# A change to a kernel

A Trainium2 kernel in raw Bass. Each change is traced through the code before it is run; then its result is given, and at the end why.

## The inputs

From the reference program:

~~~python
kernel_name = 'mk_xattn_ffn_d2_seqx_r4_3a98b7'
~~~

The reference program's inputs, by name, type and shape:

~~~text
x: float32 [4, 512, 512]
ctx_2048: float32 [4, 512, 512]
mask_BxS2_bk0: bool [4, 512]
L0_ffn_gate_w: float32 [1408, 512]
L0_ffn_up_w: float32 [1408, 512]
L0_ffn_down_w: float32 [512, 1408]
L0_ffn_gate_s: float32 [1408]
L0_ffn_up_s: float32 [1408]
L0_ffn_down_s: float32 [512]
L1_ffn_w_gate: float32 [2048, 512]
L1_ffn_w_up: float32 [2048, 512]
L1_ffn_w_down: float32 [512, 2048]
~~~

## The kernel

This version passes the check below. Parts that the changes do not touch are left out, as marked.

~~~python
import concourse.bass as bass
from concourse import mybir
from contextlib import ExitStack
T, D, B, S2 = 2048, 512, 4, 512
I0, I1 = 1408, 2048
P = 128
NT = T // P
TPB = NT // B
KD = D // P
C0, C1 = I0 // P, I1 // P
FP8_MAX, ACT_FLOOR, W_FLOOR = 448.0, 1e-4, 1e-6
Q_EPS, LN_EPS = 1e-5, 1e-5
ROUND_INT = 1.5 * 2.0 ** 23
ROUND_E4M3 = 1.5 * 2.0 ** 20
E4M3_LEAST = 2.0 ** -6
EXPONENT = 0x7F800000
MASKED = -1e30
ISQ_D, ISQ_I1 = float(D) ** -0.5, float(I1) ** -0.5
SM_SCALE = float(D) ** -0.5
def fused_blocks(nc, x, ctx_t, ctx_n, mask, gate_t, up_t, down_t, gate_s, up_s, down_s,
                 wg_t, wu_t, wd_t, had512, had128, eye, half, out):
    fp32, bf16, fp16 = mybir.dt.float32, mybir.dt.bfloat16, mybir.dt.float16
    i32, u8 = mybir.dt.int32, mybir.dt.uint8
    ALU = mybir.AluOpType
    ACT = mybir.ActivationFunctionType
    AX = mybir.AxisListType
    RMAX, RADD = bass.bass_isa.ReduceOp.max, bass.bass_isa.ReduceOp.add
    with ExitStack() as ctx:
        def sb(name, shape, dt=fp32):
            return ctx.enter_context(nc.sbuf_tensor(name, shape, dt))
        def sem(name):
            return ctx.enter_context(nc.semaphore(name))
        X = sb("X", [P, NT, D])
# ... lines 34 to 50 left out
        valid = sb("valid", [P, B])
        wabs = sb("wabs", [P, 3, NT])
        wsum = sb("wsum", [P, 3])
        wtot = sb("wtot", [P, 3])
# ... lines 55 to 62 left out
        KB = 256
        arena = sb("arena", [P, 161 * KB])
        def cut(kb, words, dt=fp32):
            a = arena[:, int(kb * KB):int(kb * KB) + words]
            return a if dt == fp32 else a.bitcast(dt)
# ... lines 68 to 84 left out
        hl = cut(93, 2816, fp16).rearrange("p (c m) -> p c m", c=C0)
        xhT = cut(104, 1024, fp16).rearrange("p (k m) -> p k m", k=KD)
        xlT = cut(108, 1024, fp16).rearrange("p (k m) -> p k m", k=KD)
        b_xn = [cut(112 + 2 * t, 512) for t in range(4)]
        b_sil = [cut(120 + 2 * u, 512) for u in range(2)]
        b_h = [cut(124 + 2 * u, 512) for u in range(2)]
# ... lines 91 to 102 left out
        HA = [cut(82 + 8 * u, 2048) for u in range(2)]
        HB = cut(98, 2048)
        HC = [cut(106 + 8 * u, 2048) for u in range(2)]
        hT = cut(122, 2048).rearrange("p (c m) -> p c m", c=C1)
        Y = cut(130, 2048)
# ... lines 108 to 121 left out
        ps = ctx.enter_context(nc.psum_tensor("ps", [P, 8, 512], fp32))
        def bank(i):
            return ps[:, i, :]
        def bank4(i):
            return ps[:, i, :].rearrange("p (k m) -> p k m", k=4)
        x_in = [sem(f"x_in{e}") for e in range(B)]
        cT_in, const_in, row_in, had_in = [sem(f"cT_in{e}") for e in range(B)], sem("const_in"), sem("row_in"), sem("had_in")
        w0_in, c_round, c_pround = sem("w0_in"), sem("c_round"), sem("c_pool_round")
        w1a_in = [sem("w1a_in0"), sem("w1a_in1")]
        w1a_done = sem("w1a_done")
# ... lines 132 to 137 left out
        for g in "abcd":
            st_step[g], st_rstd[g] = sem(g + "_stat"), sem(g + "_rstd")
        a_xn_r, a_smalls, a_v_r, a_round, a_xdq_r, a_tp, a_xT_r, a_mm, a_add = (
            sem("a_" + n) for n in ("xn_ready", "smalls", "v_ready", "rounding", "xdq_ready", "transposed", "xT_ready", "product", "added"))
        b_xn_r, b_tp, b_xh_r, b_xl_r, b_gu, b_sil_r, b_h_r, b_hh_r, b_hl_r, b_dn, b_scaled, b_add = (
            sem("b_" + n) for n in ("xn_ready", "transposed", "xh_ready", "xl_ready", "gate_up", "silu", "hidden", "hid_hi", "hid_lo", "down", "scaled", "added"))
        ctx2_in = sem("ctx2_in")
        c_xn_r, c_tp, c_xT_r, c_sc, c_neg, c_p_r, c_ptp, c_pT_r, c_ro, c_norm, c_add = (
            sem("c_" + n) for n in ("xn_ready", "transposed", "xT_ready", "scores", "neg_max", "probs", "probs_transposed", "pT_ready", "readout", "norm", "added"))
        d_xn_r, d_tp, d_xh_r, d_xl_r, d_f, d_fsm, d_fr, d_q_r, d_qtp, d_qT_r, d_gu, d_sil_r, d_h_r = (
            sem("d_" + n) for n in ("xn_ready", "transposed", "xh_ready", "xl_ready", "fwht", "front_smalls", "front_rounded", "q_ready", "q_transposed", "qT_ready", "gate_up", "silu", "hidden"))
# ... lines 149 to 154 left out
        def tile_of(t, j):
            return t[:, bass.ds(j, 1), :].rearrange("p a d -> p (a d)")
        def wait(eng, s, v):
            if not isinstance(v, int) or v > 0:
                eng.wait_ge(s, v)
        def tiles(eng, body, lead, lag):
            first = lag + 2 + lag % 2
            end = NT - lead - (NT - lead) % 2
            for k in range(-lead, first):
                body(k, k % 2)
            with eng.Fori(first // 2, end // 2) as pair:
                for u in range(2):
                    body(2 * pair + u, u)
            for k in range(end, NT + lag):
                body(k, k % 2)
        def blocks(t, e):
            return t[:, e, :, :].rearrange("p k (n m) -> p (k n) m", m=P)
        def flat(t, e):
            return t[:, e, :, :].rearrange("p k m -> p (k m)")
        def spread(t, e):
            return t[:, e, :].unsqueeze(2).to_broadcast([P, 16, P])
        def on(j):
            return not isinstance(j, int) or 0 <= j < NT
        block = ctx.enter_context(nc.Block())
        w1_src = [w.rearrange("(k p) i -> p k i", p=P) for w in (wg_t, wu_t)] + [wd_t.rearrange("(c p) n -> p c n", p=P)]
        def w1_chunk(n):
            if n < 8:
                return w1_src[n // 4][:, n % 4, :]
            return w1_src[2][:, 4 * (n - 8):4 * (n - 8) + 4, :]
        @block.sync
        def _(sp):
            for e in range(B):
                sp.dma_start(ctxT[:, e, :, :], ctx_t[e].rearrange("(k p) m -> p k m", p=P)).then_inc(cT_in[e], 16)
                sp.dma_start(X[:, TPB * e:TPB * e + TPB, :], x_v[:, TPB * e:TPB * e + TPB, :]).then_inc(x_in[e], 16)
                if e == 0:
                    for dst, src in ((I32[:, :], eye), (mhalf[:, :], half)):
# ... lines 191 to 193 left out
            for dst, src in ((gs[:, :], gate_s), (us[:, :], up_s), (ds_row[:, :], down_s), (cut(156, 512).bitcast(i32)[0:1, :], mask)):
                sp.dma_start(dst, src).then_inc(row_in, 16)
            def w1a_load(k):
                if k >= 2:
                    sp.wait_ge(w1a_done, 3 * (k - 1))
                for i in range(2):
                    sp.dma_start(w1a[k % 2][:, i, :], w1_src[i][:, k // 4, D * (k % 4):D * (k % 4) + D]).then_inc(w1a_in[k % 2], 16)
                sp.dma_start(w1a[k % 2][:, 2, :], w1_src[2][:, k, :]).then_inc(w1a_in[k % 2], 16)
            for k in range(NT):
                w1a_load(k)
            sp.wait_ge(a_add, NT)
            sp.wait_ge(bc_sb, 2)
            for n in range(12):
                if n >= 2:
                    sp.wait_ge(w1_done, n - 1)
                elif n == 0:
                    sp.wait_ge(w1a_done, 3 * NT)
                sp.dma_start(w1raw[n % 2], w1_chunk(n)).then_inc(w1_in[n % 2], 16)
            sp.wait_ge(w1_done, 12)
            for e in range(B):
                if e == 1:
                    sp.wait_ge(b_add, NT)
                if e:
                    sp.wait_ge(ctx2_in, 32 * e)
                for t, src in enumerate((ctx_t, ctx_n)):
                    sp.dma_start(ctxs[:, B - 1 - e, t, :, :], src[e].rearrange("(k p) m -> p k m", p=P)).then_inc(ctx2_in, 16)
            for j in range(0, NT, TPB):
                sp.wait_ge(d_add, j + TPB)
                sp.dma_start(out_v[:, j:j + TPB, :], X[:, j:j + TPB, :]).then_inc(out_done, 16)
            sp.wait_ge(out_done, 16 * B)
        @block.gpsimd
        def _(pool):
            def root(g, j, u):
                pool.wait_ge(st_step[g], 4 * j + 4)
                nc.gpsimd.tensor_tensor(rstd[:, u, :], ve[:, u, :], mhalf[:, :], ALU.pow).then_inc(st_rstd[g], 1)
            def maxima(e):
                pool.wait_ge(c_amax, e + 1)
                nc.gpsimd.partition_all_reduce(cmxa[:, e, :], cmx[:, e, :], P, RMAX).then_inc(c_all, 1)
            def context_rounding(e, step):
                n = 3 * (e - 1)
                if step == 0:
                    pool.wait_ge(wdq_r, e)
                    pool.wait_ge(c_step, 7 * e + 7)
                    nc.gpsimd.tensor_tensor(flat(wdq, e), flat(wdq, e), flat(ctxT, e), ALU.add).then_inc(c_pround, 1)
                elif step == 1:
                    pool.wait_ge(c_pround, 2 * e - 1)
                    nc.gpsimd.tensor_tensor(flat(wdq, e), flat(wdq, e), flat(ctxT, e), ALU.subtract).then_inc(c_pround, 1)
                else:
                    pool.wait_ge(c_pround, 2 * e)
                    nc.gpsimd.tensor_tensor(blocks(wdq, e), blocks(wdq, e), spread(csd, e), ALU.mult).then_inc(wdq_r, 1)
            pool.wait_ge(const_in, 32)
            maxima(0)
            for j in range(NT):
                if 3 <= j < B + 2:
                    maxima(j - 2)
                root("a", j, j % 2)
                if j == 3:
                    for dst, src in ((gW, gate_t.rearrange("(k p) i -> p k i", p=P)), (uW, up_t.rearrange("(k p) i -> p k i", p=P)),
                                     (dW, down_t.rearrange("(c p) n -> p c n", p=P))):
                        pool.dma_start(dst, src).then_inc(w0_in, 16)
                if 3 <= j < 12:
                    context_rounding((j - 3) // 3 + 1, (j - 3) % 3)
            pool.wait_ge(prep, 1)
            nc.gpsimd.partition_all_reduce(wtot[:, :], wsum[:, :], P, RADD).then_inc(prep, 1)
            tiles(pool, lambda k, u: on(k) and root("b", k, u), 0, 0)
            tiles(pool, lambda k, u: on(k) and root("c", k, u), 0, 0)
            def butterfly(j, u, s):
                src, dst = (HA[u], HB, HA[u], HB)[s], (HB, HA[u], HB, HC[u])[s]
                if s == 0:
                    pool.wait_ge(d_h_r, 4 * j + 4)
                wait(pool, d_bf, 4 * j + s)
                wait(pool, d_bfs, 4 * j + s)
                if s == 3:
                    wait(pool, d_htp, 4 * j - 4)
                a, b = (t.rearrange("p (a t w) -> p a t w", t=2, w=P << s) for t in (src, dst))
                nc.gpsimd.tensor_tensor(b[:, :, 1, :], a[:, :, 0, :], a[:, :, 1, :], ALU.subtract).then_inc(d_bfs, 1)
            def d_body(k, u):
                if on(k - 1):
                    butterfly(k - 1, 1 - u, 0)
                if on(k + 2):
                    root("d", k + 2, u)
                if on(k - 1):
                    for s in range(1, 4):
                        butterfly(k - 1, 1 - u, s)
            tiles(pool, d_body, 2, 1)
        def bf_bank(i):
            return ps[:, i, :].bitcast(bf16).rearrange("p (c m) -> p c m", c=8)
        qT_bank = ps[:, 4, 0:256].bitcast(bf16).rearrange("p (k m) -> p k m", k=KD)
        def used(c, n):
            return n - 1 if c >= 2 else (n, n - 2)[c]
        @block.scalar
        def _(act):
            def a_body(k, u):
                if on(k + 1):
                    w = 1 - u
                    act.wait_ge(a_smalls, 5 * (k + 1) + 5)
                    wait(act, a_round, 4 * k)
                    for b in range(KD):
                        nc.scalar.activation(a_v[w][:, b * P:b * P + P], a_xn[w][:, b * P:b * P + P], ACT.Copy,
                                             scale=a_sm[:, w, 3, b:b + 1]).then_inc(a_v_r, 1)
                if on(k):
                    act.wait_ge(a_round, 4 * k + 4)
                    wait(act, a_tp, k - 1)
                    for b in range(KD):
                        nc.scalar.activation(a_xdq[u][:, b * P:b * P + P], a_q[u][:, b * P:b * P + P], ACT.Copy,
                                             scale=a_sm[:, u, 4, b:b + 1]).then_inc(a_xdq_r, 1)
                    act.wait_ge(a_tp, k + 1)
                    wait(act, a_mm, k - 1)
                    nc.scalar.activation(a_xT[u], bank4(u), ACT.Copy).then_inc(a_xT_r, 1)
                    act.wait_ge(w1a_in[u], 48 * (k // 2) + 48 if isinstance(k, int) else 24 * (k - u) + 48)
                    for i in range(3):
                        nc.scalar.activation(w1a[u][:, i, :], w1a[u][:, i, :], ACT.Abs,
                                             accum_out=wabs[:, i, bass.ds(k, 1)]).then_inc(w1a_done, 1)
            tiles(act, a_body, 1, 0)
            def b_evac(g, t):
                act.wait_ge(b_tp, 4 * g + t + 1)
                if t == 0:
                    wait(act, b_gu, C0 * g)
                nc.scalar.activation(xhT[:, :, t * P:t * P + P], bank4(4 + t % 2), ACT.Copy).then_inc(b_xh_r, 1)
            def b_high(g, c):
                act.wait_ge(b_h_r, C0 * g + c + 1)
                if c == 0:
                    wait(act, b_dn, 4 * g)
                nc.scalar.activation(hh[:, c, :], b_h[c % 2], ACT.Copy).then_inc(b_hh_r, 1)
            def b_group(g, last):
                for c in range(C0):
                    n = C0 * g + c
                    act.wait_ge(b_gu, n + 1)
                    wait(act, b_h_r, used(c, n))
                    nc.scalar.activation(b_sil[c % 2], bank(2 * (c % 2)), ACT.Silu, scale=gs[:, c:c + 1]).then_inc(b_sil_r, 1)
                    if c >= 1:
                        b_high(g, c - 1)
                b_high(g, C0 - 1)
                if not last:
                    for t in range(4):
                        b_evac(g + 1, t)
            act.wait_ge(a_add, NT)
            act.wait_ge(row_in, 64)
            for t in range(4):
                b_evac(0, t)
            b_group(0, False)
            with act.Fori(1, 3) as g:
                b_group(g, False)
            b_group(3, True)
            def c_body(k, u):
                w = 1 - u
                if on(k + 1):
                    act.wait_ge(c_tp, k + 2)
                    wait(act, c_sc, k)
                    nc.scalar.activation(c_xT[w], bank4(w), ACT.Copy).then_inc(c_xT_r, 1)
                if on(k - 1):
                    act.wait_ge(c_ptp, k)
                    wait(act, c_ro, k - 2)
                    nc.scalar.activation(c_pT[w], bank4(4 + w), ACT.Copy).then_inc(c_pT_r, 1)
                if on(k):
                    act.wait_ge(c_neg, 2 * k + 2)
                    wait(act, c_ptp, k - 1)
                    wait(act, c_norm, 2 * k - 2)
                    nc.scalar.activation(c_p[u], bank(2 + u), ACT.Exp, bias=c_sm[:, u, 1:2], scale=SM_SCALE,
                                         accum_out=c_sm[:, u, 2:3]).then_inc(c_p_r, 1)
            act.wait_ge(b_add, NT)
            act.wait_ge(w1_done, 12)
            tiles(act, c_body, 1, 1)
            def d_silu(k, u, n):
                i = 4 * k + n
                act.wait_ge(d_gu, i + 1)
                wait(act, d_h_r, i - 1)
                nc.scalar.activation(d_sil[n % 2], bank(2 * (n % 2)), ACT.Silu, scale=f_sm[:, u, 4:5]).then_inc(d_sil_r, 1)
            def d_body(k, u):
                w = 1 - u
                front, mid, back, out_part = on(k + 1), on(k), on(k - 2), on(k - 3)
                if front:
                    act.wait_ge(d_tp, k + 2)
                    wait(act, d_f, k + 1)
                    nc.scalar.activation(d_xh, bank4(4), ACT.Copy).then_inc(d_xh_r, 1)
                if mid:
                    d_silu(k, u, 0)
                if out_part:
                    for n in range(2):
                        act.wait_ge(d_yqtp, 2 * (k - 3) + n + 1)
                        if n == 0:
# ... lines 375 to 378 left out
                if back:
                    for n in range(4):
                        act.wait_ge(d_htp, 4 * (k - 2) + n + 1)
                        if n == 0:
                            wait(act, d_y, 4 * (k - 2))
                        nc.scalar.activation(hT[:, 4 * n:4 * n + 4, :], bank4(6 + n % 2), ACT.Copy).then_inc(d_hT_r, 1)
                if mid:
                    d_silu(k, u, 2)
# ... lines 387 to 402 left out
                if back:
# ... lines 404 to 406 left out
                    for i in range(2):
                        nc.scalar.activation(yr[:, 1024 * i:1024 * i + 1024], Y[:, 1024 * i:1024 * i + 1024], ACT.Copy,
                                             bias=ROUND_INT, scale=y_sm[:, u, 7:8]).then_inc(d_yr, 1)
            act.wait_ge(c_add, NT)
            tiles(act, d_body, 1, 3)
        @block.vector
        def _(dve):
            V = nc.vector
            def stats(g, j, u):
                s = st_step[g]
                wait(dve, s, 4 * j - 4)
                wait(dve, st_rstd[g], j - 1)
                V.bn_stats(bn[:, u, :], tile_of(X, j)).then_inc(s, 1)
                dve.wait_ge(s, 4 * j + 1)
                V.memset(carrier[:, u:u + 1], 0.0).then_inc(s, 1)
                V.bn_aggr(mv[:, u, :], bn[:, u, :]).then_inc(s, 1)
                dve.wait_ge(s, 4 * j + 3)
                V.tensor_scalar(ve[:, u, :], mv[:, u, 1:2], LN_EPS, None, ALU.add).then_inc(s, 1)
            def norm(g, j, u, dst, ready):
                dve.wait_ge(st_rstd[g], j + 1)
                V.tensor_scalar(dst, tile_of(X, j), mv[:, u, 0:1], rstd[:, u, :], ALU.subtract, ALU.mult).then_inc(ready, 1)
            dve.wait_ge(const_in, 32)
            V.tensor_copy(I16[:, :], I32[:, :]).then_inc(eye16, 1)
            def context_scales(e):
                n = 7 * e
                dve.wait_ge(cT_in[e], 16)
                V.tensor_reduce(cmx[:, e, :], blocks(ctxT, e), AX.X, ALU.max, apply_absolute_value=True).then_inc(c_amax, 1)
                dve.wait_ge(c_all, e + 1)
                V.tensor_scalar(csafe[:, e, :], cmxa[:, e, :], W_FLOOR, None, ALU.max).then_inc(c_step, 1)
                dve.wait_ge(c_step, n + 1)
                V.reciprocal(cinv[:, e, :], csafe[:, e, :]).then_inc(c_step, 1)
                V.tensor_scalar(csd[:, e, :], csafe[:, e, :], 1.0 / FP8_MAX, None, ALU.mult).then_inc(c_step, 1)
                dve.wait_ge(c_step, n + 3)
                V.tensor_scalar(cinv[:, e, :], cinv[:, e, :], FP8_MAX, None, ALU.mult).then_inc(c_step, 1)
            def context_grid(e):
                n = 7 * e + 4
                dve.wait_ge(c_step, n)
                V.tensor_tensor(blocks(wdq, e), blocks(ctxT, e), spread(cinv, e), ALU.mult).then_inc(c_step, 1)
                dve.wait_ge(c_step, n + 1)
                grid = flat(ctxT, e)
                V.tensor_scalar(grid.bitcast(i32), flat(wdq, e).bitcast(i32), EXPONENT, None, ALU.bitwise_and).then_inc(c_step, 1)
                dve.wait_ge(c_step, n + 2)
                V.tensor_scalar(grid, grid, E4M3_LEAST, ROUND_E4M3, ALU.max, ALU.mult).then_inc(c_step, 1)
# ... lines 450 to 453 left out
            dve.wait_ge(c_round, 1)
            V.tensor_tensor(flat(wdq, 0), flat(wdq, 0), flat(ctxT, 0), ALU.subtract).then_inc(c_round, 1)
            dve.wait_ge(c_round, 2)
            V.tensor_tensor(blocks(wdq, 0), blocks(wdq, 0), spread(csd, 0), ALU.mult).then_inc(wdq_r, 1)
# ... lines 458 to 463 left out
                dve.wait_ge(a_smalls, n + 1)
                V.tensor_scalar(safe, a, ACT_FLOOR, None, ALU.max).then_inc(a_smalls, 1)
                dve.wait_ge(a_smalls, n + 2)
                V.reciprocal(inv, safe).then_inc(a_smalls, 1)
                V.tensor_scalar(back, safe, 1.0 / FP8_MAX, None, ALU.mult).then_inc(a_smalls, 1)
                dve.wait_ge(a_smalls, n + 4)
                V.tensor_scalar(to8, inv, FP8_MAX, None, ALU.mult).then_inc(a_smalls, 1)
            def a_rounding(j, u):
                n = 4 * j
                dve.wait_ge(a_v_r, 4 * j + 4)
                wait(dve, a_round, n)
                V.tensor_scalar(a_pow.bitcast(i32), a_v[u].bitcast(i32), EXPONENT, None, ALU.bitwise_and).then_inc(a_round, 1)
                dve.wait_ge(a_round, n + 1)
                V.tensor_scalar(a_grid, a_pow, E4M3_LEAST, ROUND_E4M3, ALU.max, ALU.mult).then_inc(a_round, 1)
                dve.wait_ge(a_round, n + 2)
                V.tensor_tensor(a_t, a_v[u], a_grid, ALU.add).then_inc(a_round, 1)
                dve.wait_ge(a_round, n + 3)
                wait(dve, a_xdq_r, 4 * j - 4)
                V.tensor_tensor(a_q[u], a_t, a_grid, ALU.subtract).then_inc(a_round, 1)
            def a_body(k, u):
                w = 1 - u
                if isinstance(k, int) and 1 <= k < B:
                    context_scales(k)
                    context_grid(k)
                if isinstance(k, int) and 1 < k <= B:
                    dve.wait_ge(x_in[k - 1], 16)
                if on(k + 2):
                    stats("a", k + 2, u)
                if on(k):
                    a_rounding(k, u)
                if on(k + 1):
                    wait(dve, a_v_r, 4 * k)
                    wait(dve, a_xdq_r, 4 * k)
                    norm("a", k + 1, w, a_xn[w], a_xn_r)
                    a_scales(k + 1, w)
                if on(k - 2):
                    dve.wait_ge(a_mm, k - 1)
                    V.tensor_tensor(tile_of(X, k - 2), tile_of(X, k - 2), bank(2 + u), ALU.add).then_inc(a_add, 1)
            dve.wait_ge(x_in[0], 16)
            tiles(dve, a_body, 2, 2)
            V.memset(one_f[:, :], 1.0).then_inc(prep0, 1)
            V.memset(one_bf[:, :], 1.0).then_inc(prep0, 1)
            dve.wait_ge(row_in, 64)
            V.tensor_reduce(vrow[:, :], mrow[:, :].rearrange("p (e m) -> p e m", e=B), AX.X, ALU.max).then_inc(prep0, 1)
            V.tensor_scalar(mbias[:, :], mrow[:, :], 1.0, -MASKED, ALU.subtract, ALU.mult).then_inc(prep0, 1)
            dve.wait_ge(bc_ps, 1)
            V.tensor_copy(ds_bc[:, :], bank(7)).then_inc(bc_sb, 1)
            V.tensor_copy(valid[:, :], bank(6)[:, 0:B]).then_inc(bc_sb, 1)
            dve.wait_ge(w1a_done, 3 * NT)
            V.tensor_reduce(wsum[:, :], wabs[:, :, :], AX.X, ALU.add).then_inc(prep, 1)
            dve.wait_ge(prep, 2)
            V.tensor_scalar(wscale[:, :], wtot[:, :], 1.0 / (D * I1), Q_EPS, ALU.mult, ALU.max).then_inc(prep, 1)
            dve.wait_ge(prep, 3)
            V.tensor_scalar(thr[:, :], wscale[:, :], 0.5, None, ALU.mult).then_inc(prep, 1)
            V.tensor_scalar(nthr[:, :], wscale[:, :], -0.5, None, ALU.mult).then_inc(prep, 1)
            def b_stats(g, t):
                stats("b", 4 * g + t, t % 2)
            def b_norm(g, t):
                wait(dve, b_tp, 4 * g + t - 3)
                norm("b", 4 * g + t, t % 2, b_xn[t], b_xn_r)
            def b_low(g, t):
                j = 4 * g + t
                dve.wait_ge(b_xh_r, j + 1)
                V.tensor_tensor(xlT[:, :, t * P:t * P + P], bank4(4 + t % 2), xhT[:, :, t * P:t * P + P],
                                ALU.subtract).then_inc(b_xl_r, 1)
            def h_low(g, c):
                dve.wait_ge(b_hh_r, C0 * g + c + 1)
                if c == 0:
                    wait(dve, b_dn, 4 * g)
                V.tensor_tensor(hl[:, c, :], b_h[c % 2], hh[:, c, :], ALU.subtract).then_inc(b_hl_r, 1)
            def round_weights(n, u, i):
                dve.wait_ge(w1_in[u], (n - u) * 8 + 16)
                wait(dve, w1_done, n - 1)
                V.tensor_scalar(b_mark[u], w1raw[u], nthr[:, bass.ds(i, 1)], None, ALU.is_lt).then_inc(w1_mark, 1)
                dve.wait_ge(w1_mark, n + 1)
                V.scalar_tensor_tensor(W1[:, bass.ds(n, 1), :].rearrange("p a w -> p (a w)"), w1raw[u], thr[:, bass.ds(i, 1)],
                                       b_mark[u], ALU.is_gt, ALU.subtract).then_inc(w1_done, 1)
            def b_group(g, last):
                for c in range(C0):
                    n = C0 * g + c
                    dve.wait_ge(b_sil_r, n + 1)
                    wait(dve, b_hl_r, used(c, n))
                    V.scalar_tensor_tensor(b_h[c % 2], bank(2 * (c % 2) + 1), us[:, c:c + 1], b_sil[c % 2],
                                           ALU.mult, ALU.mult).then_inc(b_h_r, 1)
                    if c >= 1:
                        h_low(g, c - 1)
                    if not last:
                        if c in (1, 3, 5, 7):
                            b_stats(g + 1, c // 2)
                        if c in (2, 4, 6, 8):
                            b_norm(g + 1, c // 2 - 1)
                            round_weights(4 * g + c // 2 - 1, (c // 2 - 1) % 2, g)
                h_low(g, C0 - 1)
                if not last:
                    for t in range(4):
                        b_low(g + 1, t)
                for t in range(4):
                    j = 4 * g + t
                    dve.wait_ge(b_dn, j + 1)
                    wait(dve, b_add, j - 1)
                    V.tensor_tensor(b_tmp[t % 2], bank(6 + t % 2), ds_bc[:, :], ALU.mult).then_inc(b_scaled, 1)
                    dve.wait_ge(b_scaled, j + 1)
                    V.tensor_tensor(tile_of(X, j), tile_of(X, j), b_tmp[t % 2], ALU.add).then_inc(b_add, 1)
            dve.wait_ge(a_add, NT)
            dve.wait_ge(bc_sb, 2)
            dve.wait_ge(prep, 5)
            for t in range(4):
                b_stats(0, t)
                b_norm(0, t)
            for t in range(4):
                b_low(0, t)
            b_group(0, False)
            with dve.Fori(1, 3) as g:
                b_group(g, False)
            b_group(3, True)
            def c_body(k, u):
                w = 1 - u
                if on(k + 2):
                    stats("c", k + 2, u)
                if on(k - 1):
                    dve.wait_ge(c_p_r, k)
                    wait(dve, c_add, k - 2)
                    V.reciprocal(c_sm[:, w, 3:4], c_sm[:, w, 2:3]).then_inc(c_norm, 1)
                    e = (k - 1) // 4
                    dve.wait_ge(c_norm, 2 * k - 1)
                    V.tensor_tensor(c_sm[:, w, 4:5], c_sm[:, w, 3:4], valid[:, bass.ds(e, 1)], ALU.mult).then_inc(c_norm, 1)
                if on(k + 2):
                    wait(dve, c_tp, k + 1)
                    norm("c", k + 2, u, c_xn[u], c_xn_r)
                if on(k):
                    dve.wait_ge(c_sc, k + 1)
                    wait(dve, c_p_r, k - 1)
                    V.tensor_reduce(c_sm[:, u, 0:1], bank(2 + u), AX.X, ALU.max, negate=True).then_inc(c_neg, 1)
                    dve.wait_ge(c_neg, 2 * k + 1)
                    V.tensor_scalar(c_sm[:, u, 1:2], c_sm[:, u, 0:1], SM_SCALE, None, ALU.mult).then_inc(c_neg, 1)
                if on(k - 1):
                    dve.wait_ge(c_norm, 2 * k)
                    dve.wait_ge(c_ro, k)
                    V.scalar_tensor_tensor(tile_of(X, k - 1), bank(6 + w), c_sm[:, w, 4:5], tile_of(X, k - 1),
                                           ALU.mult, ALU.add).then_inc(c_add, 1)
            dve.wait_ge(b_add, NT)
            dve.wait_ge(w1_done, 12)
            tiles(dve, c_body, 2, 1)
            def d_hidden(k, u, n):
                i = 4 * k + n
                dve.wait_ge(d_sil_r, i + 1)
                if n == 0:
                    wait(dve, d_bf, 4 * k - 4)
                    wait(dve, d_bfs, 4 * k - 4)
                V.scalar_tensor_tensor(HA[u][:, D * n:D * n + D], bank(2 * (n % 2) + 1), f_sm[:, u, 5:6], d_sil[n % 2],
                                       ALU.mult, ALU.mult).then_inc(d_h_r, 1)
            def butterfly(j, u, s):
                src, dst = (HA[u], HB, HA[u], HB)[s], (HB, HA[u], HB, HC[u])[s]
                if s == 0:
                    dve.wait_ge(d_h_r, 4 * j + 4)
                wait(dve, d_bf, 4 * j + s)
                wait(dve, d_bfs, 4 * j + s)
                if s == 3:
                    wait(dve, d_htp, 4 * j - 4)
                a, b = (t.rearrange("p (a t w) -> p a t w", t=2, w=P << s) for t in (src, dst))
                V.tensor_tensor(b[:, :, 0, :], a[:, :, 0, :], a[:, :, 1, :], ALU.add).then_inc(d_bf, 1)
# ... lines 625 to 655 left out
            def d_body(k, u):
                w = 1 - u
                front, mid, bfly, back, out_part = on(k + 1), on(k), on(k - 1), on(k - 2), on(k - 3)
                if out_part:
                    j = k - 3
                    for i in range(2):
                        part = slice(1024 * i, 1024 * i + 1024)
                        dve.wait_ge(d_yr, 2 * j + i + 1)
                        wait(dve, d_yqtp, 2 * j)
                        V.tensor_scalar(yq[:, part], yr[:, part], ROUND_INT, None, ALU.subtract).then_inc(d_yq_r, 1)
                if front:
                    dve.wait_ge(d_xh_r, k + 2)
                    V.tensor_tensor(d_xl, bank4(4), d_xh, ALU.subtract).then_inc(d_xl_r, 1)
                if mid:
                    d_hidden(k, u, 0)
                if bfly:
                    butterfly(k - 1, w, 0)
                if on(k + 2):
                    stats("d", k + 2, u)
                if mid:
                    d_hidden(k, u, 1)
                if bfly:
                    butterfly(k - 1, w, 1)
                if out_part:
                    dve.wait_ge(d_dn, j + 1)
                    V.scalar_tensor_tensor(tile_of(X, j), bank(5), y_sm[:, w, 8:9], tile_of(X, j),
                                           ALU.mult, ALU.add).then_inc(d_add, 1)
                if on(k + 2):
                    wait(dve, d_tp, k + 1)
                    norm("d", k + 2, u, d_xn[u], d_xn_r)
                if front:
                    front_scales(k + 1, w)
# ... lines 688 to 691 left out
                if front:
                    dve.wait_ge(d_fr, k + 2)
                    wait(dve, d_qtp, k + 1)
                    V.tensor_scalar(d_q, d_r, ROUND_INT, None, ALU.subtract).then_inc(d_q_r, 1)
                if back:
                    back_scales(k - 2, u)
                if mid:
                    d_hidden(k, u, 3)
                if bfly:
                    butterfly(k - 1, w, 3)
            dve.wait_ge(c_add, NT)
            tiles(dve, d_body, 2, 3)
        @block.tensor
        def _(pe):
            M = nc.tensor.matmul
            def transposes(dst, src, eye_sb, done):
                for b in range(KD):
                    last = nc.tensor.transpose(dst[:, b, :], src[:, b * P:b * P + P], eye_sb)
                last.then_inc(done, 1)
            def a_body(k, u):
                pe.wait_ge(a_xdq_r, 4 * k + 4)
                wait(pe, a_xT_r, k - 1)
                transposes(bank4(u), a_xdq[u], I32[:, :], a_tp)
                pe.wait_ge(a_xT_r, k + 1)
                wait(pe, a_add, k - 1)
                pe.wait_ge(wdq_r, k // 4 + 1)
                for b in range(KD):
                    last = M(bank(2 + u), a_xT[u][:, b, :],
                             wdq[:, bass.ds(k // 4, 1), b, :].rearrange("p a m -> p (a m)"), start=(b == 0), stop=(b == KD - 1))
                last.then_inc(a_mm, 1)
            pe.wait_ge(const_in, 32)
            tiles(pe, a_body, 0, 0)
            def b_transpose(g, t):
                j = 4 * g + t
                pe.wait_ge(b_xn_r, j + 1)
                wait(pe, b_xl_r, j - 1)
                transposes(bank4(4 + t % 2), b_xn[t], I32[:, :], b_tp)
            def b_group(g, last_group):
                pe.wait_ge(b_xl_r, 4 * g + 4)
                for c in range(C0):
                    wait(pe, b_h_r, used(c, C0 * g + c))
                    for i, W in enumerate((gW, uW)):
                        for b in range(KD):
                            for part in (xhT, xlT):
                                last = M(bank(2 * (c % 2) + i), W[:, b, c * P:c * P + P], part[:, b, :],
                                         start=(b == 0 and part is xhT), stop=(b == KD - 1 and part is xlT))
                    last.then_inc(b_gu, 1)
                if not last_group:
                    for t in range(4):
                        b_transpose(g + 1, t)
                for t in range(4):
                    wait(pe, b_scaled, 4 * g + t - 1)
                    for c in range(C0):
                        if t == 0:
                            pe.wait_ge(b_hl_r, C0 * g + c + 1)
                        for part in (hh, hl):
                            last = M(bank(6 + t % 2), part[:, c, t * P:t * P + P], dW[:, c, :],
                                     start=(c == 0 and part is hh), stop=(c == C0 - 1 and part is hl))
                    last.then_inc(b_dn, 1)
            pe.wait_ge(prep0, 4)
            pe.wait_ge(row_in, 64)
            M(bank(7), one_f[:, :], ds_row[:, :], start=True, stop=True)
            M(bank(6)[:, 0:B], one_f[:, :], vrow[:, :], start=True, stop=True).then_inc(bc_ps, 1)
            pe.wait_ge(a_add, NT)
            pe.wait_ge(w0_in, 48)
            pe.wait_ge(bc_sb, 2)
            for t in range(4):
                b_transpose(0, t)
            b_group(0, False)
            with pe.Fori(1, 3) as g:
                b_group(g, False)
            b_group(3, True)
            def c_body(k, u):
                w = 1 - u
                if on(k + 1):
                    pe.wait_ge(c_xn_r, k + 2)
                    wait(pe, c_xT_r, k)
                    transposes(bank4(w), c_xn[w], I32[:, :], c_tp)
                if on(k - 1):
                    pe.wait_ge(c_p_r, k)
                    wait(pe, c_pT_r, k - 2)
                    transposes(bank4(4 + w), c_p[w], I32[:, :], c_ptp)
                if on(k):
                    e = k // 4
                    pe.wait_ge(ctx2_in, 32 * e + 32)
                    pe.wait_ge(c_xT_r, k + 1)
                    wait(pe, c_p_r, k - 1)
                    M(bank(2 + u), one_bf[:, :], mbias[:, bass.ds(S2 * e, S2)], start=True, stop=False)
                    for b in range(KD):
                        last = M(bank(2 + u), c_xT[u][:, b, :],
                                 ctxs[:, bass.ds(B - 1 - e, 1), 0, b, :].rearrange("p a m -> p (a m)"), start=False, stop=(b == KD - 1))
                    last.then_inc(c_sc, 1)
                if on(k - 1):
                    e = (k - 1) // 4
                    pe.wait_ge(c_pT_r, k)
                    wait(pe, c_add, k - 2)
                    for b in range(KD):
                        last = M(bank(6 + w), c_pT[w][:, b, :],
                                 ctxs[:, bass.ds(B - 1 - e, 1), 1, b, :].rearrange("p a m -> p (a m)"), start=(b == 0), stop=(b == KD - 1))
                    last.then_inc(c_ro, 1)
            pe.wait_ge(b_add, NT)
            tiles(pe, c_body, 1, 1)
            def gate_up(k, u, n):
                if n == 0:
                    pe.wait_ge(d_qT_r, k + 1)
                wait(pe, d_h_r, 4 * k + n - 1)
                for i, W in enumerate((Wg, Wu)):
                    for b in range(KD):
                        last = M(bank(2 * (n % 2) + i), d_qT[u][:, b, :], W[:, b, D * n:D * n + D],
                                 start=(b == 0), stop=(b == KD - 1))
                last.then_inc(d_gu, 1)
            def d_body(k, u):
                w = 1 - u
                front, mid, back, out_part = on(k + 1), on(k), on(k - 2), on(k - 3)
                if front:
                    pe.wait_ge(d_xn_r, k + 2)
                    wait(pe, d_qT_r, k + 1)
                    transposes(bank4(4), d_xn[w], I32[:, :], d_tp)
                if mid:
                    gate_up(k, u, 0)
                if out_part:
                    wait(pe, d_Y_r, 4 * (k - 3) + 4)
                    for n in range(2):
                        pe.wait_ge(d_yq_r, 2 * (k - 3) + n + 1)
                        for b in range(8):
                            last = nc.tensor.transpose(bf_bank(6 + n)[:, b, :], yq[:, (8 * n + b) * P:(8 * n + b + 1) * P], I16[:, :])
                        last.then_inc(d_yqtp, 1)
                if mid:
                    gate_up(k, u, 1)
                if out_part:
                    for c in range(C1):
                        if c % 8 == 0:
                            pe.wait_ge(d_yqT_r, 2 * (k - 3) + c // 8 + 1)
                        last = M(bank(5), yqT[:, c, :], Wd[:, c, :], start=(c == 0), stop=(c == C1 - 1))
                    last.then_inc(d_dn, 1)
                if back:
                    j = k - 2
# ... lines 829 to 831 left out
                    for n in range(4):
                        if n >= 2:
                            pe.wait_ge(d_hT_r, 4 * j + n - 1)
                        transposes(bank4(6 + n % 2), HC[u][:, D * n:D * n + D], I32[:, :], d_htp)
                if front:
                    pe.wait_ge(d_xl_r, k + 2)
                    wait(pe, d_add, k - 2)
                    for b in range(KD):
                        for part in (d_xh, d_xl):
                            last = M(bank(5), part[:, b, :], H512[:, b, :],
                                     start=(b == 0 and part is d_xh), stop=(b == KD - 1 and part is d_xl))
                    last.then_inc(d_f, 1)
                if mid:
                    gate_up(k, u, 2)
                if back:
                    for n in range(4):
# ... lines 848 to 850 left out
                        for b in range(4):
                            last = M(bank(6 + n % 2)[:, b * P:b * P + P], hT[:, 4 * n + b, :], H128[:, :], start=True, stop=True)
                        last.then_inc(d_y, 1)
                if front:
                    pe.wait_ge(d_q_r, k + 2)
# ... lines 856 to 859 left out
            pe.wait_ge(eye16, 1)
            pe.wait_ge(c_add, NT)
            tiles(pe, d_body, 1, 3)
def kernel(x, ctx_2048, mask_BxS2_bk0, L0_ffn_gate_w, L0_ffn_up_w, L0_ffn_down_w, L0_ffn_gate_s, L0_ffn_up_s,
           L0_ffn_down_s, L1_ffn_w_gate, L1_ffn_w_up, L1_ffn_w_down):
    import numpy as np
    import concourse.bacc as bacc
    from concourse.bass_utils import run_bass_kernel_spmd
    h = np.ones((1, 1), np.float32)
# ... lines 869 to 890 left out
    args = [nc.dram_tensor(f"in_{n}", a.shape, mybir.dt.from_np(a.dtype), kind="ExternalInput").ap() for n, a in arrays.items()]
    out = nc.dram_tensor("out_x", (T, D), mybir.dt.float32, kind="ExternalOutput").ap()
# ... lines 893 to 896 left out
~~~

## The check

Each version is built for the chip and then run in the instruction-level simulator with its race detector on. The run must end, and the outputs must be finite and agree with the reference within bounds. A version can fail by a data race, a semaphore race, a deadlock, NaN or inf, wrong values, a read of memory that it has not written, or a refusal by the build. The simulator fills memory that was never written with NaN and refuses most reads of bytes that still belong to an earlier tile.

## Change 1, to the kernel above

~~~diff
--- before.py
+++ after.py
@@ -328,9 +328,9 @@
                     for t in range(4):
                         b_evac(g + 1, t)
             act.wait_ge(a_add, NT)
-            act.wait_ge(row_in, 64)
             for t in range(4):
                 b_evac(0, t)
+            act.wait_ge(row_in, 64)
             b_group(0, False)
             with act.Fori(1, 3) as g:
                 b_group(g, False)
@@ -501,6 +501,22 @@
                     V.tensor_tensor(tile_of(X, k - 2), tile_of(X, k - 2), bank(2 + u), ALU.add).then_inc(a_add, 1)
             dve.wait_ge(x_in[0], 16)
             tiles(dve, a_body, 2, 2)
+            def b_stats(g, t):
+                stats("b", 4 * g + t, t % 2)
+            def b_norm(g, t):
+                wait(dve, b_tp, 4 * g + t - 3)
+                norm("b", 4 * g + t, t % 2, b_xn[t], b_xn_r)
+            def b_low(g, t):
+                j = 4 * g + t
+                dve.wait_ge(b_xh_r, j + 1)
+                V.tensor_tensor(xlT[:, :, t * P:t * P + P], bank4(4 + t % 2), xhT[:, :, t * P:t * P + P],
+                                ALU.subtract).then_inc(b_xl_r, 1)
+            dve.wait_ge(a_add, NT)
+            for t in range(4):
+                b_stats(0, t)
+                b_norm(0, t)
+            for t in range(4):
+                b_low(0, t)
             V.memset(one_f[:, :], 1.0).then_inc(prep0, 1)
             V.memset(one_bf[:, :], 1.0).then_inc(prep0, 1)
             dve.wait_ge(row_in, 64)
@@ -516,16 +532,6 @@
             dve.wait_ge(prep, 3)
             V.tensor_scalar(thr[:, :], wscale[:, :], 0.5, None, ALU.mult).then_inc(prep, 1)
             V.tensor_scalar(nthr[:, :], wscale[:, :], -0.5, None, ALU.mult).then_inc(prep, 1)
-            def b_stats(g, t):
-                stats("b", 4 * g + t, t % 2)
-            def b_norm(g, t):
-                wait(dve, b_tp, 4 * g + t - 3)
-                norm("b", 4 * g + t, t % 2, b_xn[t], b_xn_r)
-            def b_low(g, t):
-                j = 4 * g + t
-                dve.wait_ge(b_xh_r, j + 1)
-                V.tensor_tensor(xlT[:, :, t * P:t * P + P], bank4(4 + t % 2), xhT[:, :, t * P:t * P + P],
-                                ALU.subtract).then_inc(b_xl_r, 1)
             def h_low(g, c):
                 dve.wait_ge(b_hh_r, C0 * g + c + 1)
                 if c == 0:
@@ -555,23 +561,19 @@
                             round_weights(4 * g + c // 2 - 1, (c // 2 - 1) % 2, g)
                 h_low(g, C0 - 1)
                 if not last:
-                    for t in range(4):
-                        b_low(g + 1, t)
+                    b_low(g + 1, 0)
+                    b_low(g + 1, 1)
                 for t in range(4):
+                    if t in (1, 2) and not last:
+                        b_low(g + 1, t + 1)
                     j = 4 * g + t
                     dve.wait_ge(b_dn, j + 1)
                     wait(dve, b_add, j - 1)
                     V.tensor_tensor(b_tmp[t % 2], bank(6 + t % 2), ds_bc[:, :], ALU.mult).then_inc(b_scaled, 1)
                     dve.wait_ge(b_scaled, j + 1)
                     V.tensor_tensor(tile_of(X, j), tile_of(X, j), b_tmp[t % 2], ALU.add).then_inc(b_add, 1)
-            dve.wait_ge(a_add, NT)
             dve.wait_ge(bc_sb, 2)
             dve.wait_ge(prep, 5)
-            for t in range(4):
-                b_stats(0, t)
-                b_norm(0, t)
-            for t in range(4):
-                b_low(0, t)
             b_group(0, False)
             with dve.Fori(1, 3) as g:
                 b_group(g, False)
@@ -737,9 +739,11 @@
                                          start=(b == 0 and part is xhT), stop=(b == KD - 1 and part is xlT))
                     last.then_inc(b_gu, 1)
                 if not last_group:
-                    for t in range(4):
-                        b_transpose(g + 1, t)
+                    b_transpose(g + 1, 0)
+                    b_transpose(g + 1, 1)
                 for t in range(4):
+                    if t in (1, 2) and not last_group:
+                        b_transpose(g + 1, t + 1)
                     wait(pe, b_scaled, 4 * g + t - 1)
                     for c in range(C0):
                         if t == 0:
@@ -748,15 +752,15 @@
                             last = M(bank(6 + t % 2), part[:, c, t * P:t * P + P], dW[:, c, :],
                                      start=(c == 0 and part is hh), stop=(c == C0 - 1 and part is hl))
                     last.then_inc(b_dn, 1)
+            pe.wait_ge(a_add, NT)
+            pe.wait_ge(w0_in, 48)
+            for t in range(4):
+                b_transpose(0, t)
             pe.wait_ge(prep0, 4)
             pe.wait_ge(row_in, 64)
             M(bank(7), one_f[:, :], ds_row[:, :], start=True, stop=True)
             M(bank(6)[:, 0:B], one_f[:, :], vrow[:, :], start=True, stop=True).then_inc(bc_ps, 1)
-            pe.wait_ge(a_add, NT)
-            pe.wait_ge(w0_in, 48)
             pe.wait_ge(bc_sb, 2)
-            for t in range(4):
-                b_transpose(0, t)
             b_group(0, False)
             with pe.Fori(1, 3) as g:
                 b_group(g, False)
~~~

### Trace

1. Hunks in order.
   - ACT: `act.wait_ge(row_in, 64)` moves below the four `b_evac(0, t)`.
   - DVE, after `tiles(dve, a_body, 2, 2)`: `b_stats`, `b_norm` and `b_low` are defined earlier. `dve.wait_ge(a_add, NT)` and the group-0 calls now run before the `prep0` memsets, the `bc_sb` copies and the `prep` chain. Among others, they touch X, bn, mv, ve, b_xn, xlT, banks 4-5 and the "b" statistics semaphores.
   - DVE: the old definitions are removed.
   - DVE `b_group`: `b_low(g+1, 2)` and `b_low(g+1, 3)` move into the down loop at t = 1, 2. The old group-0 calls are removed after `prep, 5`.
   - PE `b_group`: transposes 2 and 3 move into the down loop at t = 1, 2.
   - PE prologue: `a_add`, `w0_in` and `b_transpose(0, t)` move ahead of the two broadcast matmuls into banks 7 and 6.

2. ACT hunk. `b_evac` reads banks 4-5 and writes xhT, and no row scale enters it. The first reader of `gs` is the Silu in `b_group`, and the moved wait still stands before that. This closes.

3. PE prologue. `b_transpose(0, 0)` waits `b_xn_r` ≥ 1, and t = 2 waits `b_xl_r` ≥ 1. PE now reaches `bc_ps` only after four transposes, so DVE must supply `b_xn_r` up to 4 and `b_xl_r` up to 2 without needing `bc_ps`. In the new DVE order those calls do come before `dve.wait_ge(bc_ps, 1)`. Between PE and DVE alone there is no cycle. What DVE itself needs is the next question.

4. DVE prologue, first trip. `b_stats(0, 0)` is `stats("b", 0, 0)`. Both conditional waits have values ≤ 0 and are skipped; the four steps raise `st_step["b"]` to 4. Then `b_norm(0, 0)` skips its `b_tp` wait (value -3) and calls `norm`, whose first line is `dve.wait_ge(st_rstd[g], j + 1)`: b_rstd ≥ 1.

   Who raises b_rstd? Only `root("b", k, u)` on the pool engine, through `.then_inc(st_rstd[g], 1)`.

5. Can the pool reach `root("b", 0, 0)`? Its program after the sixteen "a" roots is:
   - `pool.wait_ge(prep, 1)`
   - `partition_all_reduce(wtot, wsum) ... then_inc(prep, 1)`
   - `tiles(pool, ... root("b", k, u), 0, 0)`

   With lead 0 and lag 0, `first` is 2, so k = 0 is the first "b" root, and it stands behind the `prep` wait. No hunk touches the pool block.

6. Who raises `prep` from 0 to 1? The printed increments are `wsum` on DVE (1), the pool's all-reduce (2), `wscale` (3), `thr` and `nthr` (4, 5). These five account for `dve.wait_ge(prep, 5)`. The pool's own increment comes after its wait. The first must therefore be DVE's `V.tensor_reduce(wsum[:, :], wabs[:, :, :], ...)`.

   In the changed order that reduction is issued after `b_norm(0, 0)`. DVE holds at b_rstd ≥ 1 with `prep` = 0, and the pool holds at `prep` ≥ 1 with b_rstd = 0. Before the change the `prep` chain came first on DVE, so the pool was past its wait before any "b" statistic was needed. The Trainium skill's big picture says that each engine has its own instruction stream and that they meet only through semaphores, so nothing lets DVE pass the held wait to issue the reduction.

7. Does a hidden line break the cycle? The partly left-out sections on DVE lie within context rounding, `a_scales` and the d helpers. An extra `prep` increment there cannot be seen and is not assumed; the five printed increments already match the wait of 5.

8. Remaining engines then follow. PE holds at `b_xn_r` ≥ 1 in `b_transpose(0, 0)`, ACT at `b_tp` ≥ 1 in `b_evac(0, 0)`, and SP at `bc_sb` ≥ 2 before the first `w1raw` load.

9. Steady-state hunk, g = 0. PE transposes (1,0) and (1,1), does down t = 0, then transpose (1,2) with `b_xl_r` ≥ 5, which `b_low(1, 0)` supplies beforehand. DVE's `b_low(1, 2)` at t = 1 waits `b_xh_r` ≥ 7, supplied by ACT's `b_evac(1, 2)` after transpose (1,2), which of the down products follows only `b_dn` = 1. At t = 2, transpose (1,3) needs `b_xl_r` ≥ 6, from `b_low(1, 1)`. With g = 3, `last` skips all of them. This interleaving is sound by itself.

10. Early `b_norm` also drops the former `prep` ≥ 5 (hence `w1a_done` 48) ahead of the b_xn writes. Whether b_xn shares arena bytes with w1a is in left-out lines. It is moot, since no b_xn write is reached.

11. Weighing: the DVE and pool cycle is certain on every schedule and is met at the start of phase b, before any possible overlap. The forecast is that the run stops in a deadlock between `st_rstd["b"]` and `prep`.

Verdict before the run: it deadlocks (chance of passing: 2 in 100).

### Result

The version deadlocked.

~~~text
DeadlockException: Deadlock detected!
simulate(): machine quiescent with 36 timeline(s) still parked — deadlock:
  core 0 I-132: parked on SemWait { wait: SyncWait { sync_type: semaphore, id: 126, ant_name: Some("bc_sb"), wait_mode: sem_ge_imm, wait_value: Some(2), wait_reg: None }, receive_overhead_ns: 0 }
  core 0 I-1996: parked on SemWait { wait: SyncWait { sync_type: semaphore, id: 133, ant_name: Some("b_rstd"), wait_mode: sem_ge_imm, wait_value: Some(1), wait_reg: None }, receive_overhead_ns: 7 }
  core 0 I-245: parked on SemWait { wait: SyncWait { sync_type: semaphore, id: 121, ant_name: Some("prep"), wait_mode: sem_ge_imm, wait_value: Some(1), wait_reg: None }, receive_overhead_ns: 35 }
[cut]
~~~

## Trying a fix

Step 6 found this fault: `b_rstd` ≥ 1 at I-1996 is the vector engine's wait in `norm`, and `prep` ≥ 1 at I-245 is the pool's. `bc_sb` ≥ 2 at I-132 is step 8's consequence. The list is cut after these.

~~~diff
--- before.py
+++ after.py
@@ -513,4 +513,6 @@
                                 ALU.subtract).then_inc(b_xl_r, 1)
             dve.wait_ge(a_add, NT)
+            dve.wait_ge(w1a_done, 3 * NT)
+            V.tensor_reduce(wsum[:, :], wabs[:, :, :], AX.X, ALU.add).then_inc(prep, 1)
             for t in range(4):
                 b_stats(0, t)
@@ -526,6 +528,4 @@
             V.tensor_copy(ds_bc[:, :], bank(7)).then_inc(bc_sb, 1)
             V.tensor_copy(valid[:, :], bank(6)[:, 0:B]).then_inc(bc_sb, 1)
-            dve.wait_ge(w1a_done, 3 * NT)
-            V.tensor_reduce(wsum[:, :], wabs[:, :, :], AX.X, ALU.add).then_inc(prep, 1)
             dve.wait_ge(prep, 2)
             V.tensor_scalar(wscale[:, :], wtot[:, :], 1.0 / (D * I1), Q_EPS, ALU.mult, ALU.max).then_inc(prep, 1)
~~~

With `wsum` reduced before `b_stats(0, 0)`, `prep` reaches 1, the pool passes to `root("b", 0, 0)`, and `b_rstd` rises. The count still ends at 5, and the `w1a_done` wait of 48 again precedes every `b_xn` write. The remaining risk is bytes shared, in left-out lines, between the early group-0 buffers and the row constants now written or read later. The printed offsets keep the mask row apart, so a pass is likely. Chance of passing: 88 in 100.

The patched version passed the check.

The run confirms that the cycle is gone and that the `prep` chain split in two passes the simulator; the patched version was not run on a chip. It cures the fault. What it gives up is part of the early start: the group-0 statistics now stand behind `w1a_done` ≥ 48. Another place to mend would be the pool's order. No hunk of change 1 was tested alone.

## Why change 1 failed

The rule is that two engines deadlock when each holds at a wait whose increment stands behind the other's wait. It comes from the code's waits and the Trainium skill's big picture of separate instruction streams that meet only through semaphores. A chip would hang as well (not run).

The trace in hindsight. The forecast of a deadlock was right, and steps 4 to 6 decided it. Step 7's doubt about an unseen `prep` increment is settled, since I-245 is parked on `prep` ≥ 1.

Step 10 says that the early `b_norm` drops the order after `w1a_done` 48. With the pool's order unchanged, `b_rstd` ≥ 1 itself requires `prep` ≥ 1, and the `wsum` increment follows DVE's wait for 48, so no `b_xn` write could have come sooner. The patched version keeps that order, so its pass says nothing of whether b_xn shares bytes with w1a. Step 9's interleaving ran in the patched version and passed.

To carry over. When work is moved earlier on one engine, follow each semaphore it waits on to the engine that raises it, and check whether that engine first waits for something the moved work now precedes.
